# Gated cross-attention followed by a top-2 mixture-of-experts layer

A Trainium2 kernel in raw Bass, and a series of changes to it. Each change is traced through the code, then its result is given.

The kernel normalises 2048 rows in four groups, attends them to 77 context rows per batch, and then routes each row to two of eight experts. Each engine has its own instruction stream in a block, and counted semaphores order everything across engines. The expert weights arrive as 16 chunks through the three slots of `stage`; for each chunk an upper fp16 half goes to `w_hi` (chunk 0 on the Vector engine, the others by `upper` on the Scalar engine), and `lower` on the Vector engine writes the remainder to `w_lo`. `FILL` spreads that splitting over the attention rounds, and `LATE_UPPER` and `LATE_LOWER` over the first expert tiles. The eight PSUM banks of `ps` are shared between setup, attention and expert phases, with semaphores that tell the Tensor engine when a bank has been read.

## The inputs

The reference program's inputs, by name, type and shape:

~~~text
x: float32 [2, 1024, 256]
ctx_1024: float32 [2, 77, 256]
g_xattn: float32 [1]
g_ffn: float32 [1]
L0_xattn_Wq: float32 [256, 256]
L0_xattn_bq: float32 [256]
L0_xattn_Wk: float32 [256, 256]
L0_xattn_bk: float32 [256]
L0_xattn_Wv: float32 [256, 256]
L0_xattn_bv: float32 [256]
L0_ffn_gamma: float32 [256]
L0_ffn_beta: float32 [256]
L0_ffn_router_w: float32 [8, 256]
L0_ffn_W1: float32 [8, 256, 1024]
L0_ffn_W2: float32 [8, 1024, 256]
~~~

## The kernel

This version passes the check below. Parts that the changes do not touch are left out, as marked.

~~~python
from contextlib import ExitStack
import concourse.bass as bass
from concourse import mybir
ALU = mybir.AluOpType
ACT = mybir.ActivationFunctionType
AX = mybir.AxisListType
F32, F16, BF16, I32 = mybir.dt.float32, mybir.dt.float16, mybir.dt.bfloat16, mybir.dt.int32
P = 128
B, S, D = 2, 1024, 256
C = 77
KD = D // P
NT = B * S // P
G = 4
NG = NT // G
E, H = 8, 1024
HC = H // P
TOP = 2
PAIRS = TOP * NT
TILES = (TOP * B * S + E * (P - 1)) // P
EPS = 1e-5
TEMP = 1.5
BETA = 1.0 / D ** 0.5
FILL = [[], [1, 2], [3, 4], [5, 6], [7, 8]]
LATE_UPPER = [[9, 10, 11], [], [12], [13], [14], [15]]
LATE_LOWER = [[9, 10], [11], [12], [13], [14], [15]]
W_SCALE, X_SCALE, H_SCALE = 64.0, 16.0, 16.0
CHUNK = KD * H
NW = 2 * E
NSTAGE = 3
PEELED = len(LATE_LOWER)
WARM = [20, 8, 20, 10]
UNUSED = TOP * B * S
SURE = 37
def gated_attention_moe(nc, x, ctx, g_x, g_f, wq, bq, wk, bk, wv, bv, gamma, beta, router, w1, w2, out):
    with ExitStack() as stack:
        def sb(name, shape, dt=F32):
            return stack.enter_context(nc.sbuf_tensor(name, shape, dt))
        def sem(name):
            return stack.enter_context(nc.semaphore(name))
        u_rows = nc.dram_tensor("u_rows", [B * S, D], F32, kind="Internal").ap()
        z_rows = nc.dram_tensor("z_rows", [B * S + P, D], F32, kind="Internal").ap()
        w_rows = nc.dram_tensor("w_rows", [UNUSED + P, 1], F32, kind="Internal").ap()
        ps = stack.enter_context(nc.psum_tensor("ps", [P, 8, 512], F32))
        w_hi = sb("w_hi", [P, NW * CHUNK], F16)
        w_lo = sb("w_lo", [P, NW * CHUNK], F16)
        stage = sb("stage", [P, NSTAGE, CHUNK])
        xs = sb("xs", [P, NT, D])
        arena = sb("arena", [P, 7168])
        def view(start, cols, dt=F32):
            return arena[:, start:start + cols].bitcast(dt) if dt != F32 else arena[:, start:start + cols]
# ... lines 51 to 54 left out
        pT = view(5760, 512)
        late_hi = w_hi[:, (NW - 2) * CHUNK:].bitcast(F32)
        late_lo = w_lo[:, (NW - 2) * CHUNK:].bitcast(F32)
        wq_sb = late_lo[:, 0:512].rearrange("p (k n) -> p k n", k=KD)
        wk_sb = late_lo[:, 512:1024].rearrange("p (k n) -> p k n", k=KD)
# ... lines 60 to 102 left out
        r_bias = vectors[:, D + 2 + B * C:]
        tg = sb("tg", [P, 2])
        cols = sb("cols", [P, KD, 12])
        v_sb = sb("v_sb", [P, B * D])
        gk = sb("gk", [P, KD, B * C])
        rg = sb("rg", [P, KD, E])
# ... lines 109 to 135 left out
        rows_in, wq_in, wk_in, wv_in, vectors_in = (sem(n) for n in ("rows_in", "wq_in", "wk_in", "wv_in", "vectors_in"))
        w_in = [sem(f"w_in{n}") for n in range(NSTAGE)]
        const_made, const_chain = sem("const_made"), sem("const_chain")
        w_hi_made, w_lo_made = sem("w_hi_made"), sem("w_lo_made")
        setup_pe, setup_copied, vectors_made = sem("setup_pe"), sem("setup_copied"), sem("vectors_made")
        ident_made, gates_made = sem("ident_made"), sem("gates_made")
        stats1, pow1, xn_made = sem("stats1"), sem("pow1"), sem("xn_made")
        x_turned, xT_made = sem("x_turned"), sem("xT_made")
# ... lines 144 to 165 left out
        N_ROWS, N_VECTORS = 6, 3
        N_CONST = 10
        x_view = x.rearrange("b (p i) d -> b p i d", p=P)
        u_view = u_rows.rearrange("(p t) d -> p t d", p=P)
        def group(ap, g):
            return ap[g // 2, :, G * (g % 2):G * (g % 2) + G, :]
        def weight_source(n):
            e = n // 2
            if n % 2 == 0:
                return w1[e].rearrange("(k p) n -> p k n", p=P)
            return w2[e].rearrange("(c p) n -> p c n", p=P)
# ... lines 177 to 192 left out
        def tiles_used(engine):
            return nc.values_load(etab[0:1, TILES:TILES + 1], engines=(engine,), min_val=0, max_val=TILES,
                                  skip_runtime_bounds_check_because="a count of tiles, which the shapes bound")
        def late(which, j):
            return which[j] if isinstance(j, int) and j < PEELED else []
        block = stack.enter_context(nc.Block())
        @block.sync
        def _(sp):
            def load_x(g):
                sp.dma_start(xs[:, G * g:G * g + G, :], group(x_view, g)).then_inc(x_in[g], 16)
            load_x(0)
            for w_sb, w, landed in ((wk_sb, wk, wk_in), (wq_sb, wq, wq_in), (wv_sb, wv, wv_in)):
                sp.dma_start(w_sb, w.rearrange("(k p) n -> p k n", p=P)).then_inc(landed, 16)
            load_x(1)
            for g in range(2, NG):
                load_x(g)
            for n in range(NW):
                if n >= NSTAGE:
                    sp.wait_ge(w_hi_made, n - NSTAGE + 1)
                    sp.wait_ge(w_lo_made, n - NSTAGE + 1)
                shape = "p (k n) -> p k n"
                sp.dma_start(stage[:, n % NSTAGE].rearrange(shape, k=KD if n % 2 == 0 else HC),
                             weight_source(n)).then_inc(w_in[n % NSTAGE], 16)
            sp.wait_ge(all_added, 1)
            for b in range(B):
                sp.dma_start(out[b].rearrange("(p i) d -> p i d", p=P),
                             z_rows[0:B * S].rearrange("(p b i) d -> b p i d", p=P, b=B)[b]).then_inc(out_written, 16)
            sp.wait_ge(out_written, 16 * B)
        @block.gpsimd
        def _(pool):
            pool.memset(ident[:], 0.0).then_inc(const_chain, 1)
            pool.wait_ge(const_chain, 1)
            pool.affine_select(out=ident[:], in_=ident[:], compare_op=ALU.not_equal, fill=1.0, base=0,
                               pattern=[[-1, P]], channel_multiplier=1).then_inc(ident_made, 1)
            pool.memset(vectors[:], 0.0).then_inc(vectors_made, 1)
            pool.memset(ones_b[:], 1.0).then_inc(warm_made, 1)
            pool.wait_ge(vectors_made, 1)
# ... lines 230 to 235 left out
            def power_x(g):
                pool.wait_ge(stats1, g + 1)
                pool.tensor_tensor(rstd1[:, g % 2], var1[:, g % 2], expo[:], ALU.pow).then_inc(pow1, 1)
            def power_x2(g):
                pool.wait_ge(stats2, g + 1)
                pool.tensor_tensor(rstd2[:, 0, g], var2[:, 0, g], expo[:], ALU.pow).then_inc(pow_chain, 1)
                pool.wait_ge(pow_chain, g + 1)
                pool.tensor_tensor(u_bias[:, g], less_mean[:, g], rstd2[:, 0, g], ALU.mult).then_inc(pow2, 1)
                pool.tensor_tensor(rstd2[:, 1, g], var2[:, 1, g], expo[:], ALU.pow).then_inc(pow3, 1)
            power_x(0)
# ... lines 246 to 251 left out
            def numbers(ap, pattern, base, channel):
                pool.iota(ap, pattern=pattern, base=base, channel_multiplier=channel,
                          allow_small_or_imprecise_dtypes=True).then_inc(const_made, 1)
# ... lines 255 to 264 left out
            for k in range(TOP):
                pool.wait_ge(at_tile_made, k + 1)
                pool.tensor_tensor(coded[:, k, :, 1], at_tile[:, k],
                                   ttile_no[:].unsqueeze(2).to_broadcast([P, NT, TILES]), ALU.mult).then_inc(codes_made, 1)
            def gather(j):
                col = min(j, TILES - 1)
                pool.indirect_dma_start(out=ug[:, j % 3], out_offset=None, in_=u_rows,
                                        in_offset=bass.IndirectOffsetOnAxis(ap=src[:, col:col + 1], axis=0)
                                        ).then_inc(gathered[j % 3], 16)
# ... lines 274 to 278 left out
            def weigh(j):
                pool.indirect_dma_start(out=slot_w[:, j % 3:j % 3 + 1], out_offset=None, in_=w_rows,
                                        in_offset=bass.IndirectOffsetOnAxis(ap=pair[:, j:j + 1], axis=0)
                                        ).then_inc(weighed[j % 3], 16)
# ... lines 283 to 287 left out
            def add_rows(j):
                pool.wait_ge(y_out, j + 1)
                if j > 0:
                    pool.wait_ge(scattered[(j - 1) % 3], 16 * ((j - 1) // 3 + 1))
                pool.indirect_dma_start(out=z_rows, out_offset=bass.IndirectOffsetOnAxis(ap=dst[:, j:j + 1], axis=0),
                                        in_=ys[:, j % 3], in_offset=None, compute_op=ALU.add).then_inc(scattered[j % 3], 16)
            for j in range(SURE):
                if j + 3 < TILES:
# ... lines 296 to 314 left out
        def _(act):
            def upper(n):
                act.wait_ge(w_in[n % NSTAGE], 16 * (n // NSTAGE + 1))
                act.activation(w_hi[:, n * CHUNK:(n + 1) * CHUNK], stage[:, n % NSTAGE], ACT.Copy,
                               scale=W_SCALE).then_inc(w_hi_made, 1)
            def copy(to, of):
                act.activation(to, of, ACT.Copy).then_inc(setup_copied, 1)
            def turned_x(g):
                act.wait_ge(x_turned, g + 1)
                for k in range(KD):
                    act.activation(xT[:, k], ps[:, k], ACT.Copy).then_inc(xT_made, 1)
            def load_rows(to, of):
                act.dma_start(to, of).then_inc(rows_in, 16)
# ... lines 328 to 332 left out
            load_rows(rows[4:12], router)
            act.wait_ge(setup_pe, 1)
            copy(cols[:].rearrange("p k n -> p (k n)"), ps[:, 7, 0:24])
            copy(ctxT, ps[:, 6, 0:KD * B * C].rearrange("p (k c) -> p k c", k=KD))
            act.wait_ge(setup_pe, 2)
            copy(wqT, ps[:, 4].rearrange("p (m d) -> p m d", m=KD))
            act.wait_ge(setup_pe, 3)
            act.wait_ge(setup_copied, 1)
            for m in range(KD):
                act.activation(kT[:, m], ps[:, 5, m * B * C:(m + 1) * B * C], ACT.Identity,
                               bias=cols[:, m, 1:2]).then_inc(setup_copied, 1)
            turned_x(0)
            act.wait_ge(setup_pe, 4)
            copy(gk[:], ps[:, 4, 0:KD * B * C].rearrange("p (k c) -> p k c", k=KD))
            act.wait_ge(vectors_made, 1)
            copy(s_bias[0:1], ps[0:1, 7, 32:32 + B * C])
            copy(r_bias[0:1], ps[0:1, 7, 200:208])
            for k in range(KD):
                act.activation(rg[:, k], cols[:, k, 4:12], ACT.Copy, scale=cols[:, k, 2:3]).then_inc(setup_copied, 1)
            act.activation(gb16[:], cols[:, :, 2:4], ACT.Copy, scale=X_SCALE).then_inc(setup_copied, 1)
            act.wait_ge(setup_pe, 5)
            copy(v_sb[0:C], ps[0:C, 3])
            act.activation(tg[:], ps[:, 5, 400:402], ACT.Tanh).then_inc(gates_made, 1)
            def norm_u(g):
                act.wait_ge(pow2, g + 1)
                if g >= 2:
                    act.wait_ge(u_written[g - 2], 16)
                for i in range(G):
                    ins = act.activation(ub[:, g % 2, i], xs[:, G * g + i], ACT.Identity, bias=u_bias[:, g, i:i + 1],
                                         scale=rstd2[:, 0, g, i:i + 1])
                ins.then_inc(u_made, 1)
            def turned_u(g):
                act.wait_ge(u_made, g + 1)
                act.dma_start(u_view[:, G * g:G * g + G, :], ub[:, g % 2]).then_inc(u_written[g], 16)
                act.wait_ge(u_turned, g + 1)
                for k in range(KD):
                    act.activation(uT[:, k], ps[:, 6 + k], ACT.Copy).then_inc(uT_made, 1)
            for t in range(NG):
                for n in FILL[t]:
                    upper(n)
                if t >= 1:
                    norm_u(t - 1)
                act.wait_ge(centred, t + 1)
                act.activation(pr[:, t % 2], pr[:, t % 2], ACT.Exp, scale=BETA).then_inc(exped, 1)
                if t >= 1:
                    turned_u(t - 1)
                act.wait_ge(p_turned, t + 1)
                act.activation(pT[0:C], ps[0:C, 3], ACT.Copy).then_inc(pT_made, 1)
                if t + 1 < NG:
                    turned_x(t + 1)
            for n in FILL[NG]:
                upper(n)
            norm_u(NG - 1)
            turned_u(NG - 1)
            act.wait_ge(res_coded, 1)
            for t in range(NT):
                act.activation(xs[:, t], xs[:, t], ACT.Identity, bias=res_scale[:, 2, t // G, t % G:t % G + 1],
                               scale=res_scale[:, 1, t // G, t % G:t % G + 1]).then_inc(res_made, 1)
            act.wait_ge(res_made, NT)
            act.dma_start(z_rows[0:B * S].rearrange("(p t) d -> p t d", p=P), xs[:]).then_inc(z_written, 16)
            act.dma_start(z_rows[B * S:B * S + P], xs[:, 0]).then_inc(z_written, 16)
            for k in range(TOP):
                act.wait_ge(at_tile_made, k + 1)
# ... lines 396 to 398 left out
            def upper_hidden(j):
                for half in range(2):
                    part = slice(512 * half, 512 * half + 512)
                    act.wait_ge(hT_ready, j * 2 + (half + 1))
                    act.activation(hh[:, part], ps[:, 2 + half], ACT.Copy, scale=H_SCALE).then_inc(hh_made, 1)
            def step(j, s, turn):
                if not isinstance(j, int) or j > 0:
                    upper_hidden(j - 1)
                for half in range(2):
                    act.wait_ge(h_ready, j * 2 + (half + 1))
                    act.activation(hs[:, 512 * half:512 * half + 512], ps[:, half], ACT.Silu,
                                   scale=1.0 / (W_SCALE * X_SCALE)).then_inc(silu_done, 1)
                for n in late(LATE_UPPER, j + 1):
                    upper(n)
            act.activation(small[:, 0, 0:1], edge[:, 0:1], ACT.Silu)
            act.wait_ge(weights_made, 1)
            act.dma_start(w_rows[0:UNUSED].rearrange("(k p t) o -> p k (t o)", k=TOP, p=P), wts[:]).then_inc(w_written, 16)
            act.dma_start(w_rows[UNUSED:UNUSED + P], edge[:, 0:1]).then_inc(w_written, 16)
            for n in late(LATE_UPPER, 0):
                upper(n)
            def finish(n):
                upper_hidden(n - 1)
            run_tiles(act, mybir.EngineType.Activation, step, finish)
        @block.vector
        def _(dve):
            steps = [0]
            def link(ins):
                steps[0] += 1
                ins.then_inc(dve_step, 1)
                dve.wait_ge(dve_step, steps[0])
            def lower(n):
                dve.wait_ge(w_hi_made, n + 1)
                dve.scalar_tensor_tensor(out=w_lo[:, n * CHUNK:(n + 1) * CHUNK], in0=stage[:, n % NSTAGE],
                                         scalar=W_SCALE, in1=w_hi[:, n * CHUNK:(n + 1) * CHUNK],
                                         op0=ALU.mult, op1=ALU.subtract).then_inc(w_lo_made, 1)
            def moments(g, which):
                for i in range(G):
                    ins = dve.bn_stats(stats[:, i], xs[:, G * g + i])
                link(ins)
                for i in range(G):
                    ins = dve.bn_aggr(mv[:, which, g % 2, i], stats[:, i])
                link(ins)
            def variance_x(g):
                dve.wait_ge(x_in[g], 16)
                moments(g, 0)
                dve.tensor_scalar(var1[:, g % 2], mv[:, 0, g % 2, :, 1], EPS, None, ALU.add).then_inc(stats1, 1)
            def norm_x(g):
                if g == 1:
                    dve.wait_ge(setup_pe, 3)
                if g >= 2:
                    dve.wait_ge(x_turned, g - 1)
                dve.wait_ge(pow1, g + 1)
                for i in range(G):
                    ins = dve.tensor_scalar(xn[g % 2][:, i], xs[:, G * g + i], mv[:, 0, g % 2, i, 0:1],
                                            rstd1[:, g % 2, i:i + 1], ALU.subtract, ALU.mult)
                ins.then_inc(xn_made, 1)
            def centre(g):
                dve.wait_ge(scored, g + 1)
                scores = ps[:, 2, 0:G * C].rearrange("p (i c) -> p i c", i=G)
                link(dve.tensor_reduce(small[:, 0], scores, AX.X, ALU.max))
                dve.tensor_tensor(pr[:, g % 2], scores, small[:, 0].unsqueeze(2).to_broadcast([P, G, C]),
                                  ALU.subtract).then_inc(centred, 1)
            def attend(g):
                dve.wait_ge(exped, g + 1)
                link(dve.tensor_reduce(small[:, 1], pr[:, g % 2], AX.X, ALU.add))
                link(dve.reciprocal(small[:, 2], small[:, 1]))
                if g == 0:
                    dve.wait_ge(gates_made, 1)
                link(dve.tensor_scalar(small[:, 3], small[:, 2], tg[:, 0:1], None, ALU.mult))
                dve.wait_ge(attended, g + 1)
                for i in range(G):
                    row = xs[:, G * g + i]
                    ins = dve.scalar_tensor_tensor(out=row, in0=ps[:, 4 + i // 2, D * (i % 2):D * (i % 2) + D],
                                                   scalar=small[:, 3, i:i + 1], in1=row, op0=ALU.mult, op1=ALU.add)
                ins.then_inc(x2_made, 1)
                dve.wait_ge(x2_made, g + 1)
                moments(g, 1)
                mean, var = mv[:, 1, g % 2, :, 0], mv[:, 1, g % 2, :, 1]
                dve.tensor_scalar(var2[:, 0, g], var, 1.0 + EPS, EPS * EPS, ALU.mult, ALU.add)
                dve.tensor_scalar(less_mean[:, g], mean, -1.0, None, ALU.mult)
                dve.tensor_scalar(var2[:, 1, g], var, EPS, None, ALU.add).then_inc(stats2, 1)
            def choose(g):
                own = slice(G * g, G * g + G)
                dve.wait_ge(logits_done, g + 1)
                dve.tensor_copy(lg[:], ps[:, 3, 0:G * E].rearrange("p (i e) -> p i e", i=G)).then_inc(logits_read, 1)
                dve.wait_ge(logits_read, g + 1)
                for i in range(G):
                    ins = dve.max(top[:, G * g + i], lg[:, i])
                link(ins)
                for i in range(G):
                    ins = dve.max_index(top_no[:, G * g + i], top[:, G * g + i], lg[:, i])
                link(ins)
                for k in range(TOP):
                    ins = dve.tensor_tensor(sel[:, k, own], expert_no[:],
                                            top_no[:, own, k:k + 1].to_broadcast([P, G, E]), ALU.is_equal)
                link(ins)
                dve.tensor_tensor(sel_sum[:, G * E * g:G * E * (g + 1)].rearrange("p (i e) -> p i e", i=G),
                                  sel[:, 0, own], sel[:, 1, own], ALU.add).then_inc(ranked, 1)
            variance_x(0)
            variance_x(1)
            norm_x(0)
            norm_x(1)
            dve.wait_ge(w_in[0], 16)
            dve.tensor_scalar(w_hi[:, 0:CHUNK], stage[:, 0], W_SCALE, None, ALU.mult).then_inc(w_hi_made, 1)
            lower(0)
            for t in range(NG):
                centre(t)
                if t + 2 < NG:
                    variance_x(t + 2)
                for n in FILL[t]:
                    lower(n)
                if t + 2 < NG:
                    norm_x(t + 2)
                attend(t)
                if t == 1:
                    dve.wait_ge(const_made, N_CONST)
                if t >= 1:
                    choose(t - 1)
            dve.wait_ge(pow3, NG)
            link(dve.tensor_scalar(res_scale[:, 0], rstd2[:, 1], tg[:, 1:2], None, ALU.mult))
            dve.tensor_scalar(res_scale[:, 1], res_scale[:, 0], 1.0, None, ALU.add)
            dve.tensor_tensor(res_scale[:, 2], res_scale[:, 0], less_mean[:], ALU.mult).then_inc(res_coded, 1)
            for n in FILL[NG]:
                lower(n)
            choose(NG - 1)
# ... lines 524 to 527 left out
            flat = "p e t -> p (e t)"
            link(dve.tensor_tensor_scan(cum.rearrange(flat), ones_f[:], tot.rearrange(flat), 0.0, ALU.mult, ALU.add))
            link(dve.tensor_copy(edge[:, 1:E + 1], cum[:, :, NT - 1]))
            link(dve.tensor_tensor(ecnt[:, 0], edge[:, 1:E + 1], edge[:, 0:E], ALU.subtract))
            link(dve.tensor_scalar(ecnt_i[:, 0], ecnt[:, 0], float(P - 1), None, ALU.add))
            link(dve.tensor_scalar(ecnt_i[:, 1], ecnt_i[:, 0], 7, None, ALU.arith_shift_right))
            link(dve.tensor_scalar(ecnt[:, 1], ecnt_i[:, 1], 1.0, None, ALU.max))
            link(dve.tensor_tensor_scan(ecnt[:, 2], ones_f[:, 0:E], ecnt[:, 1], 0.0, ALU.mult, ALU.add))
            link(dve.tensor_tensor(ecnt[:, 3], ecnt[:, 2], ecnt[:, 1], ALU.subtract))
            link(dve.scalar_tensor_tensor(out=ecnt[:, 3], in0=ecnt[:, 3], scalar=float(P), in1=edge[:, 0:E],
                                          op0=ALU.mult, op1=ALU.subtract))
            link(dve.tensor_tensor(cum, cum, tot, ALU.subtract))
            link(dve.tensor_tensor(cum, cum, ecnt[:, 3].unsqueeze(2).to_broadcast([P, E, NT]), ALU.add))
            link(dve.tensor_tensor(pos, ps[:, 7, 0:NT * E].rearrange("p (t e) -> p t e", e=E),
                                   cum.rearrange("p e t -> p t e"), ALU.add))
            for k in range(TOP):
                ins = dve.tensor_tensor(picked[:, k], sel[:, k], pos, ALU.mult)
            link(ins)
            link(dve.tensor_reduce(slot[:, 0], picked.rearrange("p k t e -> p (k t) e"), AX.X, ALU.add))
            link(dve.tensor_copy(slot_i[:, 0], slot[:, 0]))
            dve.tensor_scalar(slot_i[:, 1], slot_i[:, 0], 7, None, ALU.arith_shift_right)
            link(dve.tensor_scalar(slot_i[:, 2], slot_i[:, 0], P - 1, None, ALU.bitwise_and))
            link(dve.tensor_copy(slot[:, 1:3], slot_i[:, 1:3]))
            tile_of = slot[:, 1].rearrange("p (k t) -> p k t", k=TOP)
# ... lines 552 to 555 left out
            for n in range(PAIRS):
                ins = dve.tensor_scalar(at_lane[:, n], lane_no[:], slot[:, 2, n:n + 1], None, ALU.is_equal)
                if n % 8 == 7:
                    ins.then_inc(coded_made, 1)
            dve.wait_ge(coded_out, 1)
            link(dve.tensor_copy(code.rearrange("p c a -> p (c a)"), ps[:, 7, 256:256 + 2 * TILES]))
            dve.scalar_tensor_tensor(out=dstf[:, 0], in0=code[:, 0], scalar=0.0, in1=unused_row[:], op0=ALU.is_equal, op1=ALU.mult)
            link(dve.scalar_tensor_tensor(out=dstf[:, 1], in0=code[:, 0], scalar=float(NT), in1=code[:, 1],
                                          op0=ALU.mult, op1=ALU.add))
            link(dve.scalar_tensor_tensor(out=pair[:], in0=dstf[:, 1], scalar=float(-NT), in1=dstf[:, 0],
                                          op0=ALU.add, op1=ALU.add))
            dve.tensor_scalar(src[:], pair[:], B * S - 1, None, ALU.bitwise_and).then_inc(index_made, 1)
            link(dve.tensor_scalar(slot_i2, pair[:], 12, 11, ALU.arith_shift_right, ALU.arith_shift_left))
            dve.wait_ge(index_made, 1)
# ... lines 570 to 575 left out
            dve.tensor_copy(etab[:, TILES:TILES + 1], ecnt[0:1, 2, E - 1:E])
            dve.tensor_scalar(etab[:, 0:TILES], etab_f, float(E - 1), float(2 * CHUNK), ALU.min, ALU.mult).then_inc(etab_made, 1)
            link(dve.tensor_copy(smx[:, 0], top[:, :, 0]))
            dve.tensor_tensor(top[:], top[:], smx[:, 0].unsqueeze(2).to_broadcast([P, NT, E]), ALU.subtract).then_inc(w_centred, 1)
            dve.wait_ge(w_exped, 1)
            link(dve.tensor_reduce(smx[:, 1], top[:], AX.X, ALU.add))
            link(dve.reciprocal(smx[:, 0], smx[:, 1]))
            link(dve.tensor_scalar(smx[:, 1], smx[:, 0], tg[:, 1:2], 1.0 / (W_SCALE * H_SCALE), ALU.mult, ALU.mult))
            for k in range(TOP):
                ins = dve.tensor_tensor(wts[:, k], top[:, :, k], smx[:, 1], ALU.mult)
            ins.then_inc(weights_made, 1)
            def prepare(j, s):
                dve.wait_ge(uT_ready, j + 1)
                for k in range(KD):
                    ins = dve.tensor_scalar(xf[:, k], ps[:, 6, k * P:(k + 1) * P], gb16[:, k, 0:1], gb16[:, k, 1:2],
                                            ALU.mult, ALU.add)
                ins.then_inc(xf_made, 1)
                dve.wait_ge(xf_made, j + 1)
                dve.tensor_copy(xh[:, s], xf).then_inc(xh_made, 1)
                dve.wait_ge(xh_made, j + 1)
                dve.tensor_tensor(xl[:, s], xf, xh[:, s], ALU.subtract).then_inc(x_ready, 1)
            def evacuate(j, s, turn):
                dve.wait_ge(y_ready, j + 1)
                if not isinstance(turn, int) or turn > 0:
                    dve.wait_ge(scattered[s], turn * 16)
                dve.wait_ge(weighed[s], turn * 16 + 16)
                dve.tensor_scalar(ys[:, s], ps[:, 7, 0:D], slot_w[:, s:s + 1], None, ALU.mult).then_inc(y_out, 1)
            def lower_hidden(j):
                for half in range(2):
                    part = slice(512 * half, 512 * half + 512)
                    dve.wait_ge(hh_made, j * 2 + (half + 1))
                    dve.scalar_tensor_tensor(out=hl[:, part], in0=ps[:, 2 + half], scalar=H_SCALE, in1=hh[:, part],
                                             op0=ALU.mult, op1=ALU.subtract).then_inc(split_done, 1)
            def step(j, s, turn):
                if not isinstance(j, int) or j > 1:
                    evacuate(j - 2, (s + 1) % 3, turn - (s < 2))
                if not isinstance(j, int) or j > 0:
                    lower_hidden(j - 1)
                prepare(j + 1, (s + 1) % 3)
                for n in late(LATE_LOWER, j):
                    lower(n)
            prepare(0, 0)
            def finish(n):
                evacuate(n - 2, (n - 2) % 3, (n - 2) // 3)
                lower_hidden(n - 1)
                evacuate(n - 1, (n - 1) % 3, (n - 1) // 3)
            run_tiles(dve, mybir.EngineType.DVE, step, finish)
        @block.tensor
        def _(pe):
            def keep_warm(times, bank):
                for _ in range(times):
                    pe.matmul(ps[:, bank].rearrange("p (n q) -> p n q", n=4), ones_b[:],
                              ones_b[:].unsqueeze(1).to_broadcast([P, 4, P]), start=True, stop=True)
# ... lines 629 to 634 left out
            for k in range(KD):
                for b in range(B):
                    n = (k * B + b) * C
                    ins = pe.transpose(ps[:, 6, n:n + C], ctx_sb[0:C, b, k * P:(k + 1) * P], ident[0:C, 0:C])
            ins.then_inc(setup_pe, 1)
            pe.wait_ge(wq_in, 16)
            for m in range(KD):
                for k in range(KD):
                    ins = pe.transpose(ps[:, 4, (m * KD + k) * P:(m * KD + k + 1) * P], wq_sb[:, k, m * P:(m + 1) * P], ident[:])
            ins.then_inc(setup_pe, 1)
            pe.wait_ge(wk_in, 16)
            pe.wait_ge(setup_copied, 2)
            for m in range(KD):
                for k in range(KD):
                    ins = pe.matmul(ps[:, 5, m * B * C:(m + 1) * B * C], wk_sb[:, k, m * P:(m + 1) * P], ctxT[:, k],
                                    start=(k == 0), stop=(k == KD - 1))
            ins.then_inc(setup_pe, 1)
            def turn_x(g):
                pe.wait_ge(xn_made, g + 1)
                for i in range(G):
                    for k in range(KD):
                        ins = pe.transpose(ps[:, k, i * P:(i + 1) * P], xn[g % 2][:, i, k * P:(k + 1) * P], ident[:])
                ins.then_inc(x_turned, 1)
            def score(g):
                if g >= 1:
                    pe.wait_ge(centred, g)
                b = g // 2
                pe.matmul(ps[:, 2, 0:G * C].rearrange("p (i c) -> p i c", i=G), ones_f[:],
                          s_bias[:, b * C:(b + 1) * C].unsqueeze(1).to_broadcast([P, G, C]), start=True, stop=False)
                pe.wait_ge(xT_made, KD * (g + 1))
                for i in range(G):
                    for k in range(KD):
                        ins = pe.matmul(ps[:, 2, i * C:(i + 1) * C], xT[:, k, i * P:(i + 1) * P],
                                        gk[:, k, b * C:(b + 1) * C], start=False, stop=(i == G - 1 and k == KD - 1))
                ins.then_inc(scored, 1)
            def turn_p(g):
                pe.wait_ge(exped, g + 1)
                if g >= 2:
                    pe.wait_ge(logits_read, g - 1)
                for i in range(G):
                    ins = pe.transpose(ps[0:C, 3, i * P:(i + 1) * P], pr[:, g % 2, i], ident[:])
                ins.then_inc(p_turned, 1)
            def attend(g):
                pe.wait_ge(pT_made, g + 1)
                if g >= 1:
                    pe.wait_ge(x2_made, g)
                for i in range(G):
                    ins = pe.matmul(ps[:, 4 + i // 2, D * (i % 2):D * (i % 2) + D], pT[0:C, i * P:(i + 1) * P],
                                    v_sb[0:C, (g // 2) * D:(g // 2 + 1) * D], start=True, stop=True)
                ins.then_inc(attended, 1)
            def turn_u(g):
                pe.wait_ge(u_made, g + 1)
                for k in range(KD):
                    for i in range(G):
                        ins = pe.transpose(ps[:, 6 + k, i * P:(i + 1) * P], ub[:, g % 2, i, k * P:(k + 1) * P], ident[:])
                ins.then_inc(u_turned, 1)
            def route(g):
                if g >= 1:
                    pe.wait_ge(logits_read, g)
                o = ps[:, 3, 0:G * E]
                pe.matmul(o.rearrange("p (i e) -> p i e", i=G), ones_f[:], r_bias.unsqueeze(1).to_broadcast([P, G, E]),
                          start=True, stop=False)
                pe.wait_ge(uT_made, KD * (g + 1))
                for i in range(G):
                    for k in range(KD):
                        ins = pe.matmul(o[:, i * E:(i + 1) * E], uT[:, k, i * P:(i + 1) * P], rg[:, k],
                                        start=False, stop=(i == G - 1 and k == KD - 1))
                ins.then_inc(logits_done, 1)
# ... lines 703 to 709 left out
                pe.matmul(ps[0:1, 7, 32:32 + B * C], cols[:, m, 0:1], kT[:, m], start=(m == 0), stop=(m == KD - 1))
            for k in range(KD):
                ins = pe.matmul(ps[0:1, 7, 200:208], cols[:, k, 3:4], cols[:, k, 4:12], start=(k == 0), stop=(k == KD - 1))
            ins.then_inc(setup_pe, 1)
            pe.wait_ge(const_made, 2)
            pe.wait_ge(setup_copied, 7)
            score(0)
            pe.wait_ge(wv_in, 16)
            pe.wait_ge(vectors_in, 16 * N_VECTORS)
            for b in range(B):
                for k in range(KD):
                    pe.matmul(ps[0:C, 3, b * D:(b + 1) * D], ctxT[:, k, b * C:(b + 1) * C], wv_sb[:, k],
                              start=(k == 0), stop=False)
                pe.matmul(ps[0:C, 3, b * D:(b + 1) * D], ones_f[:, 0:C], bv_sb, start=False, stop=True)
            pe.matmul(ps[:, 5, 400:402], ones_f[:], g_sb, start=True, stop=True).then_inc(setup_pe, 1)
            pe.wait_ge(setup_copied, 12)
            pe.wait_ge(gates_made, 1)
            for t in range(NG):
                keep_warm(WARM[1], 0)
                if t >= 1:
                    turn_u(t - 1)
                turn_p(t)
                if t + 1 < NG:
                    turn_x(t + 1)
                attend(t)
                if t >= 1:
                    route(t - 1)
                if t + 1 < NG:
                    score(t + 1)
            keep_warm(WARM[2], 0)
            turn_u(NG - 1)
            route(NG - 1)
            pe.wait_ge(ranked, NG)
            pe.matmul(ps[:, 7, 0:NT * E], before[:], sel_sum[:], start=True, stop=True)
            pe.matmul(ps[:, 7, NT * E:2 * NT * E], ones_b[:], sel_sum[:], start=True, stop=True).then_inc(counted, 1)
            for n in range(PAIRS):
                if n % 8 == 0:
                    pe.wait_ge(coded_made, n // 8 + 1)
                if n % NT == 0:
                    pe.wait_ge(codes_made, n // NT + 1)
                    pe.wait_ge(lanes_made, n // NT + 1)
                ins = pe.matmul(ps[:, 7, 256:256 + 2 * TILES], at_lane[:, n],
                                coded[:, n // NT, n % NT].rearrange("p c a -> p (c a)"),
                                start=(n == 0), stop=(n == PAIRS - 1))
            ins.then_inc(coded_out, 1)
            def turn_rows(j, s, turn):
                pe.wait_ge(gathered[s], (turn + 1) * 16)
                if not isinstance(j, int) or j > 0:
                    pe.wait_ge(x_ready, j)
                for k in range(KD):
                    ins = pe.transpose(ps[:, 6, k * P:(k + 1) * P], ug[:, s, k * P:(k + 1) * P], ident[:])
                ins.then_inc(uT_ready, 1)
            def hidden(j, s, at):
                pe.wait_ge(x_ready, j + 1)
                if j_of(j) is not None:
                    pe.wait_ge(w_lo_made, 2 * min(j_of(j), E - 1) + 2)
                for half in range(2):
                    o = ps[:, half]
                    for k in range(KD):
                        part = bass.ds(at + (k * H + half * 512), 512)
                        pe.matmul(o, xh[:, s, k], w_hi[:, part], start=(k == 0), stop=False)
                        pe.matmul(o, xh[:, s, k], w_lo[:, part], start=False, stop=False)
                        ins = pe.matmul(o, xl[:, s, k], w_hi[:, part], start=False, stop=(k == KD - 1))
                    ins.then_inc(h_ready, 1)
            def turn_hidden(j):
                for c in range(HC):
                    if c % 4 == 0:
                        pe.wait_ge(silu_done, j * 2 + (c // 4 + 1))
                    ins = pe.transpose(ps[:, 2 + c // 4, (c % 4) * P:(c % 4 + 1) * P], hs[:, c * P:(c + 1) * P], ident[:])
                    if c % 4 == 3:
                        ins.then_inc(hT_ready, 1)
            def back(j, at):
                pe.wait_ge(split_done, j * 2 + 2)
                if not isinstance(j, int) or j > 0:
                    pe.wait_ge(y_out, j)
                o = ps[:, 7, 0:D]
                for c in range(HC):
                    part = bass.ds(at + (CHUNK + c * D), D)
                    hi, lo = hh[:, c * P:(c + 1) * P], hl[:, c * P:(c + 1) * P]
                    pe.matmul(o, hi, w_hi[:, part], start=(c == 0), stop=False)
                    pe.matmul(o, hi, w_lo[:, part], start=False, stop=False)
                    ins = pe.matmul(o, lo, w_hi[:, part], start=False, stop=(c == HC - 1))
                ins.then_inc(y_ready, 1)
            def j_of(j):
                return j if isinstance(j, int) else None
            def place(j):
                return nc.values_load(etab[0:1, bass.ds(j, 1)] if not isinstance(j, int) else etab[0:1, j:j + 1],
                                      engines=(mybir.EngineType.PE,), min_val=0, max_val=(E - 1) * 2 * CHUNK,
                                      skip_runtime_bounds_check_because="the table's entries are clamped to the experts")
            known = {}
            def step(j, s, turn):
                turn_rows(j + 1, (s + 1) % 3, turn + (s == 2))
                if j_of(j) != 0:
                    turn_hidden(j - 1)
                if j_of(j) is None and s == 0:
                    pe.wait_ge(w_lo_made, NW)
                if (j_of(j) is None and s == 0) or (j_of(j) is not None and j > PEELED):
                    known["last"] = place(j - 1)
                at = place(j)
                hidden(j, s, at)
                if j_of(j) != 0:
                    back(j - 1, known["last"])
                known["last"] = at
            keep_warm(WARM[3], 0)
            pe.wait_ge(etab_made, 1)
            turn_rows(0, 0, 0)
            def finish(n):
                turn_hidden(n - 1)
                back(n - 1, place(n - 1))
            run_tiles(pe, mybir.EngineType.PE, step, finish)
_INS = ["x", "ctx_1024", "g_xattn", "g_ffn", "L0_xattn_Wq", "L0_xattn_bq", "L0_xattn_Wk", "L0_xattn_bk",
        "L0_xattn_Wv", "L0_xattn_bv", "L0_ffn_gamma", "L0_ffn_beta", "L0_ffn_router_w", "L0_ffn_W1", "L0_ffn_W2"]
def kernel(**inputs):
    import numpy as _np
    import concourse.bacc as _bacc
    from concourse import mybir as _mybir
    from concourse.bass_utils import run_bass_kernel_spmd as _run
    nc = _bacc.Bacc("TRN2", target_bir_lowering=False, num_devices=1)
    arrays, args = {}, []
    for name in _INS:
        a = _np.ascontiguousarray(inputs[name])
        arrays[f"in_{name}"] = a
        args.append(nc.dram_tensor(f"in_{name}", a.shape, _mybir.dt.from_np(a.dtype), kind="ExternalInput").ap())
    out = nc.dram_tensor("out_0", (B, S, D), F32, kind="ExternalOutput").ap()
    gated_attention_moe(nc, *args, out)
# ... lines 835 to 837 left out
~~~

## The check

Each version is built for the chip and then run in the instruction-level simulator with its race detector on. The run must end, and the outputs must be finite and agree with the reference within bounds. A version can fail by a data race (a PSUM bank conflict among them), a semaphore race, a deadlock, NaN or inf, wrong values, a read of memory that it has not written, or a refusal by the build. The simulator fills memory that was never written with NaN and refuses most reads of bytes that still belong to an earlier tile.

## Change 1, to the kernel above

~~~diff
--- before.py
+++ after.py
@@ -20,7 +20,7 @@
 EPS = 1e-5
 TEMP = 1.5
 BETA = 1.0 / D ** 0.5
-FILL = [[], [1, 2], [3, 4], [5, 6], [7, 8]]
+FILL = [[1], [2], [3, 4], [5, 6], [7, 8]]
 LATE_UPPER = [[9, 10, 11], [], [12], [13], [14], [15]]
 LATE_LOWER = [[9, 10], [11], [12], [13], [14], [15]]
 W_SCALE, X_SCALE, H_SCALE = 64.0, 16.0, 16.0
@@ -28,7 +28,7 @@
 NW = 2 * E
 NSTAGE = 3
 PEELED = len(LATE_LOWER)
-WARM = [20, 8, 20, 10]
+WARM = [20, 8, 20, 10, 0, 0]
 UNUSED = TOP * B * S
 SURE = 37
 def gated_attention_moe(nc, x, ctx, g_x, g_f, wq, bq, wk, bk, wv, bv, gamma, beta, router, w1, w2, out):
@@ -208,7 +208,8 @@
                 load_x(g)
             for n in range(NW):
                 if n >= NSTAGE:
-                    sp.wait_ge(w_hi_made, n - NSTAGE + 1)
+                    if n > NSTAGE:
+                        sp.wait_ge(w_hi_made, n - NSTAGE)
                     sp.wait_ge(w_lo_made, n - NSTAGE + 1)
                 shape = "p (k n) -> p k n"
                 sp.dma_start(stage[:, n % NSTAGE].rearrange(shape, k=KD if n % 2 == 0 else HC),
@@ -350,9 +351,6 @@
             for k in range(KD):
                 act.activation(rg[:, k], cols[:, k, 4:12], ACT.Copy, scale=cols[:, k, 2:3]).then_inc(setup_copied, 1)
             act.activation(gb16[:], cols[:, :, 2:4], ACT.Copy, scale=X_SCALE).then_inc(setup_copied, 1)
-            act.wait_ge(setup_pe, 5)
-            copy(v_sb[0:C], ps[0:C, 3])
-            act.activation(tg[:], ps[:, 5, 400:402], ACT.Tanh).then_inc(gates_made, 1)
             def norm_u(g):
                 act.wait_ge(pow2, g + 1)
                 if g >= 2:
@@ -374,6 +372,10 @@
                     norm_u(t - 1)
                 act.wait_ge(centred, t + 1)
                 act.activation(pr[:, t % 2], pr[:, t % 2], ACT.Exp, scale=BETA).then_inc(exped, 1)
+                if t == 0:
+                    act.wait_ge(setup_pe, 5)
+                    copy(v_sb[0:C], ps[0:C, 3])
+                    act.activation(tg[:], ps[:, 5, 400:402], ACT.Tanh).then_inc(gates_made, 1)
                 if t >= 1:
                     turned_u(t - 1)
                 act.wait_ge(p_turned, t + 1)
@@ -427,7 +429,8 @@
                 ins.then_inc(dve_step, 1)
                 dve.wait_ge(dve_step, steps[0])
             def lower(n):
-                dve.wait_ge(w_hi_made, n + 1)
+                if n > 0:
+                    dve.wait_ge(w_hi_made, n)
                 dve.scalar_tensor_tensor(out=w_lo[:, n * CHUNK:(n + 1) * CHUNK], in0=stage[:, n % NSTAGE],
                                          scalar=W_SCALE, in1=w_hi[:, n * CHUNK:(n + 1) * CHUNK],
                                          op0=ALU.mult, op1=ALU.subtract).then_inc(w_lo_made, 1)
@@ -499,7 +502,7 @@
             norm_x(0)
             norm_x(1)
             dve.wait_ge(w_in[0], 16)
-            dve.tensor_scalar(w_hi[:, 0:CHUNK], stage[:, 0], W_SCALE, None, ALU.mult).then_inc(w_hi_made, 1)
+            link(dve.tensor_scalar(w_hi[:, 0:CHUNK], stage[:, 0], W_SCALE, None, ALU.mult))
             lower(0)
             for t in range(NG):
                 centre(t)
@@ -725,8 +728,8 @@
             pe.wait_ge(setup_copied, 12)
             pe.wait_ge(gates_made, 1)
             for t in range(NG):
-                keep_warm(WARM[1], 0)
                 if t >= 1:
+                    keep_warm(WARM[1], 0)
                     turn_u(t - 1)
                 turn_p(t)
                 if t + 1 < NG:
~~~

The change moves chunk 1 into round 0 of `FILL`, stops chunk 0 from counting in `w_hi_made` and lowers the waits on it by one, moves the `v_sb` and `tg` writes behind the first Exp, and drops round 0's `keep_warm`. Two things are to be checked: whether each lowered wait still covers its chunk's `w_hi` write and `stage` read, and whether the moved writes close no cycle of waits.

Chunk 0 of `w_hi` is written inside `link(...)`, which waits on `dve_step` for that very instruction, so `lower(0)` needs no other wait. From chunk 1 on, only `upper(n)` raises `w_hi_made`, once each for 1 to 15; the Trainium skill's page "PSUM — Partial Sum Buffer" calls the ScalarE queue strict FIFO. Value n therefore proves `upper(n)`, which is what `lower(n)` waits for. Chunk n reloads the slot of chunk n - 3. SP's waits at n - 3 and n - 2 prove `upper(n - 3)` and `lower(n - 3)`; for n = 3, `w_lo_made` at 1 stands behind both Vector reads.

Round 0 on ACT needs `w_in[1]`, loaded without a wait, and then `centred` at 1. `centre(0)` needs `score(0)`, which needs `setup_copied` at 7 and `xT_made` at 2, both raised before round 0. PE issues `score(0)` and the fifth `setup_pe` ahead of its waits for 12 and `gates_made`. DVE waits for `gates_made` only in `attend(0)`, after `centre(0)`. No circle closes.

Verdict: it passes the check.

Result: the version passed the check.

## Change 2, on top of change 1

~~~diff
--- before.py
+++ after.py
@@ -351,6 +351,9 @@
             for k in range(KD):
                 act.activation(rg[:, k], cols[:, k, 4:12], ACT.Copy, scale=cols[:, k, 2:3]).then_inc(setup_copied, 1)
             act.activation(gb16[:], cols[:, :, 2:4], ACT.Copy, scale=X_SCALE).then_inc(setup_copied, 1)
+            act.wait_ge(setup_pe, 5)
+            copy(v_sb[0:C], ps[0:C, 3])
+            act.activation(tg[:], ps[:, 5, 400:402], ACT.Tanh).then_inc(gates_made, 1)
             def norm_u(g):
                 act.wait_ge(pow2, g + 1)
                 if g >= 2:
@@ -372,10 +375,6 @@
                     norm_u(t - 1)
                 act.wait_ge(centred, t + 1)
                 act.activation(pr[:, t % 2], pr[:, t % 2], ACT.Exp, scale=BETA).then_inc(exped, 1)
-                if t == 0:
-                    act.wait_ge(setup_pe, 5)
-                    copy(v_sb[0:C], ps[0:C, 3])
-                    act.activation(tg[:], ps[:, 5, 400:402], ACT.Tanh).then_inc(gates_made, 1)
                 if t >= 1:
                     turned_u(t - 1)
                 act.wait_ge(p_turned, t + 1)
@@ -734,6 +733,7 @@
                 turn_p(t)
                 if t + 1 < NG:
                     turn_x(t + 1)
+                keep_warm(WARM[4], 2)
                 attend(t)
                 if t >= 1:
                     route(t - 1)
@@ -816,6 +816,7 @@
             keep_warm(WARM[3], 0)
             pe.wait_ge(etab_made, 1)
             turn_rows(0, 0, 0)
+            keep_warm(WARM[5], 0)
             def finish(n):
                 turn_hidden(n - 1)
                 back(n - 1, place(n - 1))
~~~

The change puts the `v_sb` copy and the Tanh back before the round loop on the Scalar engine and adds calls of `keep_warm` with `WARM[4]` on bank 2 and `WARM[5]` on bank 0. Two things are to be checked: whether PE reaches the fifth `setup_pe` without anything issued after that wait, and whether the added calls leave unread scores in bank 2 intact.

Between the new place of `act.wait_ge(setup_pe, 5)` and the one in the version it starts from, ACT issues `upper(1)`, the wait for `centred` and the Exp. They raise `w_hi_made` and `exped`. ACT has already waited for `setup_pe` at 4. From there to 5, PE waits for `const_made` at 2, `setup_copied` at 7, `xT_made` at 2, `wv_in` and `vectors_in`. The seventh `setup_copied` increment is that of `s_bias`, and both `xT_made` increments come from `turned_x(0)`; ACT issues these ahead of the wait. `score(0)` skips its `centred` wait because g is 0. PE therefore reaches 5 using nothing from that stretch. Tanh then raises `gates_made`, and ACT enters round 0, where `upper(1)` and the Exp serve DVE and PE.

`WARM` is `[20, 8, 20, 10, 0, 0]`, so both added calls loop over `range(0)` and issue no matmul. The bank 2 call also stands behind `turn_p(t)`, which waits for `exped` at t + 1. The Exp behind that waited for `centred`, raised by the last read of these scores. Bank 2 holds nothing unread there.

Verdict: it passes the check.

Result: the version passed the check.

## Change 3, on top of change 1

~~~diff
--- before.py
+++ after.py
@@ -728,12 +728,13 @@
             pe.wait_ge(setup_copied, 12)
             pe.wait_ge(gates_made, 1)
             for t in range(NG):
+                keep_warm(WARM[1], 0)
                 if t >= 1:
-                    keep_warm(WARM[1], 0)
                     turn_u(t - 1)
                 turn_p(t)
                 if t + 1 < NG:
                     turn_x(t + 1)
+                keep_warm(WARM[4], 2)
                 attend(t)
                 if t >= 1:
                     route(t - 1)
@@ -816,6 +817,7 @@
             keep_warm(WARM[3], 0)
             pe.wait_ge(etab_made, 1)
             turn_rows(0, 0, 0)
+            keep_warm(WARM[5], 0)
             def finish(n):
                 turn_hidden(n - 1)
                 back(n - 1, place(n - 1))
~~~

The change runs `keep_warm(WARM[1], 0)` in round 0 again and adds calls of `keep_warm` with `WARM[4]` on bank 2 and `WARM[5]` on bank 0. Two things are to be checked: whether `turned_x(0)` has finished reading bank 0 before round 0's matmuls overwrite it, and whether the `WARM[4]` call leaves bank 2 free of writes that `centre` could meet.

`WARM[1]` is 8, so round 0 issues eight matmuls, each writing all 4 × 128 = 512 columns of bank 0. The data there before them is what `turn_x(0)` wrote, and its reader is `act.activation(xT[:, k], ps[:, k], ACT.Copy)` with k = 0. Both copies of `turned_x(0)` raise `xT_made`. PE passes `pe.wait_ge(xT_made, KD * (g + 1))` with g = 0, a wait for 2, inside `score(0)`, which stands ahead of the round loop. Bank 0 has been read when the first of the eight starts. The next reader, `turned_x(1)`, waits for `x_turned` at 2, which `turn_x(1)` raises behind these matmuls; on PE matmuls complete in program order.

`WARM[4]` and `WARM[5]` are 0, so those calls run `range(0)` and issue nothing. The bank 2 call also follows `turn_p(t)`, whose wait for `exped` at t + 1 depends on `centred` at t + 1, raised by the last read of `scores` in `centre(t)`. The next scores come from `score(t + 1)` at the end of the round. `centre` meets no foreign write.

Verdict: it passes the check.

Result: the version passed the check.

## Change 4, to the kernel above

~~~diff
--- before.py
+++ after.py
@@ -20,7 +20,7 @@
 EPS = 1e-5
 TEMP = 1.5
 BETA = 1.0 / D ** 0.5
-FILL = [[], [1, 2], [3, 4], [5, 6], [7, 8]]
+FILL = [[1], [2], [3, 4], [5, 6], [7, 8]]
 LATE_UPPER = [[9, 10, 11], [], [12], [13], [14], [15]]
 LATE_LOWER = [[9, 10], [11], [12], [13], [14], [15]]
 W_SCALE, X_SCALE, H_SCALE = 64.0, 16.0, 16.0
~~~

The change moves chunk 1 from round 1 to round 0 of `FILL`, for both `upper` on the Scalar engine and `lower` on the Vector engine, and leaves every semaphore as it was. Two things are to be checked: whether `w_hi_made` at 1 still proves to `lower(0)` that chunk 0 of `w_hi` is written, and whether `lower(1)` in round 0 waits on nothing that needs later Vector work.

`w_hi_made` has two writers: DVE with chunk 0's `dve.tensor_scalar`, and ACT with each `upper(n)`. With 1 in `FILL[0]`, ACT issues `upper(1)` ahead of round 0's `act.wait_ge(centred, t + 1)`, behind `w_in[1]` at 16. ACT's earlier wait for `x_turned` at 1 leads back to `norm_x(0)`, while DVE writes chunk 0 after `norm_x(1)`. The two increments are unordered, so value 1 can mean either chunk.

`lower(1)` asks for 2, which needs both increments in either order. `upper(1)` needs only its load, which SP issues without a wait, so no circle arises there.

SP reaches `sp.wait_ge(w_hi_made, n - NSTAGE + 1)` for n = 3 unhindered, and asks for 1: either engine can meet it, a semaphore race. The wait of `lower(0)` for 1 has the same fault, but stands behind chunk 0's arrival. There a chip's result is at risk: after `upper(1)`, `lower(0)` may read chunk 0 right behind its write, and "VectorE: DVE Perf Modes" in the Trainium skill says the DRAIN does not protect such a read.

Verdict: it fails with a semaphore race.

Result: the version failed with a semaphore race.

~~~text
SemaphoreRace: Activation (I-686) increments semaphore 114:w_hi_made from 1 to 2 and is not ordered after SP (I-63)'s wait for it >= 1, which can be met by DVE (I-999) (incremented it to 1) and also by this update: on hardware the wait may pass after either.
~~~
